# A change to a kernel

A Trainium2 kernel in Tile for eight cores. Each change is traced through the code before it is run; then its result is given, and at the end why.

## The inputs

From the reference program:

~~~python
kernel_name = 'mk_flamingo_gated_d1_seqx_r8_1a69ce'
~~~

The reference program's inputs, by name, type and shape, before any split over the cores:

~~~text
x: bfloat16 [128, 64, 128]
ctx_768: bfloat16 [128, 64, 96]
g_xattn: bfloat16 [1]
g_ffn: bfloat16 [1]
L0_xattn_g_x: bfloat16 [128]
L0_xattn_b_x: bfloat16 [128]
L0_xattn_g_c: bfloat16 [96]
L0_xattn_b_c: bfloat16 [96]
L0_xattn_Wq: bfloat16 [128, 1024]
L0_xattn_Wk: bfloat16 [96, 1024]
L0_xattn_Wv: bfloat16 [96, 1024]
L0_xattn_Wo: bfloat16 [1024, 128]
L0_ffn_router_w: bfloat16 [128, 14]
L0_ffn_w1: bfloat16 [14, 128, 256]
L0_ffn_b1: bfloat16 [14, 256]
L0_ffn_w2: bfloat16 [14, 256, 128]
L0_ffn_b2: bfloat16 [14, 128]
~~~

## The kernel

This version passes the check below. Parts that the changes do not touch are left out, as marked.

~~~python
import itertools
import ml_dtypes
import numpy as np
from contextlib import ExitStack
import concourse.bass as bass
import concourse.tile as tile
from concourse import mybir
from concourse.libnrt import PhysicalAddress, get_dma_mask_from_physical, logical_to_physical_core_id
BF = mybir.dt.bfloat16
FP16 = mybir.dt.float16
F32 = mybir.dt.float32
AF = mybir.ActivationFunctionType
ALU = mybir.AluOpType
AX = mybir.AxisListType
NG = 4
FLAGOP = ALU.is_lt
E = 14
CAP = 64
NS = E * CAP
EPS = 1e-5
def input_shard_spec():
    c = ("core_a", "core_b", "hbm")
    return {"x": (c, None, None), "ctx_768": (c, None, None)}
class VB:
    def __init__(self, shape, dtype):
        self.shape, self.dtype = shape, dtype
        self.bank, self.ap = None, None
class Op:
    __slots__ = ("eng", "cost", "fn", "r", "w", "vbs", "grp", "est", "deps", "act", "idx", "start", "end", "chosen", "key", "nd", "outs", "late", "wc", "mode")
class Sched:
    LAT = 190
    TICK0, TICK = 1930, 3413
    def __init__(self):
        self.ops, self.last_w, self.readers, self.ready = [], {}, {}, {}
        self.grp = 0
    def arrive(self, key, t):
        self.ready[key] = t
    def op(self, eng, cost, fn, r=(), w=(), act=None, key=None, mode=0, wc=None):
        o = Op()
        o.eng, o.cost, o.fn, o.r, o.w, o.act, o.mode = eng, cost, fn, list(r), list(w), act, mode
        o.wc = wc if wc is not None else 0 if isinstance(cost, dict) else cost / 0.515
        o.vbs = list({id(k): k for k in o.r + o.w if isinstance(k, VB)}.values())
        deps = set()
        for k in o.r:
            if k in self.last_w:
                deps.add(self.last_w[k])
            self.readers.setdefault(k, []).append(o)
        for k in o.w:
            if k in self.last_w:
                deps.add(self.last_w[k])
            deps.update(self.readers.get(k, []))
        for k in o.w:
            self.last_w[k] = o
            self.readers[k] = []
        deps.discard(o)
        o.deps, o.idx, o.grp, o.outs = deps, len(self.ops), self.grp, []
        o.est = key if key is not None else max(
            [d.est + 150 + (min(d.cost.values()) if isinstance(d.cost, dict) else d.cost) for d in deps if d.grp == o.grp] + [0])
        for d in deps:
            d.outs.append(o)
        self.ops.append(o)
        return o
    def tails(self):
        tail = {}
        for o in reversed(self.ops):
            tail[o] = (min(o.cost.values()) if isinstance(o.cost, dict) else o.cost) + 150 + max(
                [tail[x] for x in o.outs if x.grp == o.grp], default=0)
        top = max(tail[o] for o in self.ops if o.grp == 1)
        for o in self.ops:
            o.late = top - tail[o]
    def clock(self, cols, t):
        k = (t - self.TICK0) // self.TICK
        if cols.get(k - 1, 0) < 3060:
            return 1.61
        return 1.0 if cols.get(k - 2, 0) >= 3060 else 0.83
# ... lines 76 to 86 left out
        table, mode, cols = None, 0, {}
# ... lines 88 to 142 left out
    def best(self):
        self.tails()
        plans = [(self.place(*p)[0] or 1e9, p) for p in itertools.product((1500, 3000, 5000), (0.1, 0.2, 0.4), (1, 2), (False, True), (0, 200, 500))]
        plans.sort()
        print("plans", plans[:8])
        plans += [(self.place(*p, seed)[0] or 1e9, (*p, seed)) for _, p in plans[:4] for seed in range(1, 16)]
        plans.sort()
        print("plans", plans[:8])
        return self.place(*plans[0][1])
def kernel(tc: tile.TileContext, ins: dict, outs: list) -> None:
# ... lines 153 to 159 left out
    eoff_np = np.tile((np.arange(E) * CAP / 128.0), (128, 2)).astype(bf)
    cb_np = np.concatenate([np.triu(np.ones((128, 128)), 1).astype(bf), np.ones((128, 128), dtype=bf), eoff_np], axis=1)
    ch_np = np.concatenate([np.tile(np.arange(NS, dtype=np.float16), (128, 1)), np.eye(128, dtype=np.float16)], axis=1)
    p = np.arange(128, dtype=np.float32)[:, None]
    cf_np = np.concatenate([
        -p,
        np.tile(np.arange(14, 0, -1, dtype=np.float32), (128, 2)),
        np.eye(128, dtype=np.float32),
        np.tile(np.arange(E, dtype=np.float32) * CAP, (128, 2)),
# ... lines 169 to 175 left out
    with ExitStack() as es:
# ... lines 177 to 179 left out
        def sb(shape, dtype, name):
            if name not in made:
                made[name] = const.tile(shape, dtype, name=name)
            return made[name]
# ... lines 184 to 189 left out
        wk = sb([96, 1024], BF, "wk")
        wv = sb([96, 1024], BF, "wv")
        wo = sb([128, 8, 128], BF, "wo")
        w1 = sb([128, E, 256], BF, "w1")
        w1r = sb([128, E, 256], BF, "w1r")
        w1p = sb([128, E, 256], BF, "w1p")
        w2 = sb([128, E, 256], BF, "w2")
        mhalf = sb([128, 4], F32, "mhalf")
        ca = sb([128, 256], BF, "ca")
        cb = sb([128, 256 + 28], BF, "cb")
        ch = sb([128, NS + 128], FP16, "ch")
        cf = sb([128, 1 + 28 + 128 + 28], F32, "cf")
        gbx = sb([128, 2], BF, "gbx")
        gbc = sb([96, 2], BF, "gbc")
        gates = sb([128, 2], BF, "gates")
        rwb = sb([128, E], BF, "rwb")
        rwc = sb([128, E], F32, "rwc")
        b2b = sb([128, 7, 128], BF, "b2b")
        tg = sb([128, 2], F32, "tg")
        wqT = sb([128, 8, 128], BF, "wqT")
        wkT = sb([128, 8, 96], BF, "wkT")
        wvT = sb([128, 8, 96], BF, "wvT")
        Mw = sb([128, 16, 96], BF, "Mw")
        Ww = sb([96, 16, 128], BF, "Ww")
        rv = sb([128, 8], BF, "rv")
        cvec = sb([128, 128], F32, "cvec")
        rcall = sb([128, NG, 4, 4, 2], BF, "rcall")
        over = sb([128, NG, 2, E], F32, "over")
        ident, blk1s = ca[:, 0:128], ca[:, 128:256]
        tri, ones, eoff = cb[:, 0:128], cb[:, 128:256], cb[:, 256:284]
        iotaP, identH = ch[:, 0:NS], ch[:, NS:NS + 128]
        pneg = cf[:, 0:1]
        desc = cf[:, 1:29].rearrange("p (t e) -> p t e", t=2)
        identF = cf[:, 29:157]
        eoffF = cf[:, 157:185].rearrange("p (t e) -> p t e", t=2)
        nc.gpsimd.memset(mhalf[:], -0.5)
        nc.gpsimd.memset(first[:], 0.0)
        w1src = ins["L0_ffn_w1"][:, :, :]
        with nc.allow_non_contiguous_dma(reason="small vectors"):
            nc.sync.dma_start(out=wq[:], in_=ins["L0_xattn_Wq"][:, :])
            nc.scalar.dma_start(out=xs[:, 0], in_=xr[:, 0])
            nc.sync.dma_start(out=ca[:], in_=ca_d[:, :])
            nc.scalar.dma_start(out=wk[:], in_=ins["L0_xattn_Wk"][:, :])
            nc.sync.dma_start(out=cs[:, 0:2], in_=cr[:, 0:2])
# ... lines 234 to 236 left out
            nc.scalar.dma_start(out=gbx[:, 1:2], in_=ins["L0_xattn_b_x"][:].rearrange("(p o) -> p o", o=1))
            nc.sync.dma_start(out=wv[:], in_=ins["L0_xattn_Wv"][:, :])
            nc.sync.dma_start(out=wo[:], in_=ins["L0_xattn_Wo"][:, :].rearrange("(k p) d -> p k d", p=128))
            nc.sync.dma_start(out=xs[:, 1:NG], in_=xr[:, 1:NG])
            nc.sync.dma_start(out=cs[:, 2:8], in_=cr[:, 2:8])
# ... lines 242 to 254 left out
        S = Sched()
        for k, t in (("start", 488), ("pad", 5050), ("pstart", 1975), ("wq", 3150), ("x0", 3350), ("ca", 3530), ("wk", 4130), ("c0", 4420), ("gbx", 5300), ("gbc", 4600),
                     ("wv", 5200), ("wo", 6700), ("x1", 7300), ("c1", 8100), ("gates", 8500), ("rwb", 8700), ("cb", 8900), ("cf", 9200), ("w1", 12000),
                     ("w1r", 14800), ("ch", 15600), ("b1", 15700), ("w2", 18300), ("b2", 19600)):
            S.arrive(k, t)
        def vb(shape, dtype=F32):
            return VB(shape, dtype)
        PEC = 0.515
        def copy(dst, src_fn, vbk, w, n, r=(), bf_psum=False, scale=None, key=None):
            def fn(e):
                s = src_fn()
                if e == "act":
                    nc.scalar.activation(dst, s, AF.Copy if scale is None else AF.Identity,
                                         **({} if scale is None else {"scale": scale}))
                elif scale is None:
                    nc.vector.tensor_copy(dst, s)
                else:
                    nc.vector.tensor_scalar(dst, s, scale, None, ALU.mult)
            ex = 0 if scale is None else 95
            S.op(("act", "dve"), {"act": 55 + n / 1.2 + ex, "dve": 68 + n / (1.92 if bf_psum else 0.96) + ex * 0.6}, fn,
                 r=[vbk, *r], w=[w], key=key)
        def mms(cols, calls, r, w, cost=None, key=None, mode=0, wc=None):
            def fn(e):
                for c in calls:
                    c()
            S.op("pe", cost if cost is not None else cols * PEC + 3, fn, r=r, w=w, key=key, mode=mode, wc=wc if wc is not None else cols)
        def dve(cost, fn, r, w, key=None):
            S.op("dve", cost, lambda e: fn(), r=r, w=w, key=key)
        def pool(cost, fn, r, w, key=None):
            S.op("pool", cost, lambda e: fn(), r=r, w=w, key=key)
        def act(cost, fn, r, w, table=None, key=None):
            S.op("act", cost, lambda e: fn(), r=r, w=w, act=table, key=key)
        def ln_stats(views, mv, i0, rkeys, w, cost, key=None):
            sts = [sb([128, 6], F32, f"st_{w}_{i}") for i in range(len(views))]
            def f():
                for v, st in zip(views, sts):
                    nc.vector.bn_stats(st[:], v)
                for i, st in enumerate(sts):
                    nc.vector.bn_aggr(mv[:, i0 + i], st[:])
            dve(cost, f, rkeys, [w], key=key)
        def setup_front():
            wz = sb([128, 512], BF, "wz")
            dve(274, lambda: nc.vector.memset(wz[:], 0.0), ["start"], ["wz"], key=-9000)
            wb = vb([128, 512])
            S.op("pe", 1589, lambda e: [nc.tensor.matmul(wb.ap[:], wz[:, 0:128], wz[:], start=True, stop=True) for _ in range(6)], r=["wz"], w=[wb], key=-9000)
            wd = sb([128, 1], F32, "wd")
            dve(70, lambda: nc.vector.tensor_copy(wd[:], wb.ap[:, 0:1]), [wb], ["wd"], key=1000)
            act(200, lambda: nc.scalar.activation(tg[:], gates[:], AF.Tanh), ["gates"], ["tg"], "exp", key=4000)
            for nm, src, dst, n in (("q", wq, wqT, 128), ("k", wk, wkT, 96)):
                for i in range(2):
                    b = vb([128, 4, n], BF)
                    mms(4 * n, [(lambda b=b, k=k, src=src, n=n, i=i: nc.tensor.transpose(b.ap[:, k], src[:, (4 * i + k) * 128:(4 * i + k + 1) * 128],
                                                                                        ident[0:n, 0:n])) for k in range(4)],
                        ["ca", "w" + nm], [b], key=0, wc=4 * n * n / 128)
                    copy(dst[:, 4 * i:4 * i + 4], lambda b=b: b.ap[:], b, f"{nm}T{i}", 4 * n, bf_psum=True, key=0)
            pad = vb([128, 512])
            S.op("pe", 3 * 263, lambda e: [nc.tensor.matmul(pad.ap[:], wz[:, 0:128], wz[:], start=True, stop=True) for _ in range(3)], r=["wz", "pad"], w=[pad], key=-9000, wc=1536)
            for q in range(4):
                b = vb([128, 4, 96])
                heads = [h for h in range(16) if h % 2 == q % 2][(q // 2) * 4:(q // 2) * 4 + 4]
                def f(e, b=b, heads=heads):
                    for i, h in enumerate(heads):
                        lo = (h % 2) * 64
                        nc.tensor.matmul(b.ap[:, i], wqT[lo:lo + 64, h // 2], wkT[lo:lo + 64, h // 2], start=True, stop=True)
                S.op("pe", 4 * 48 * PEC + 60, f, r=[f"qT{q // 2}", f"kT{q // 2}"], w=[b], key=0, mode=2, wc=192)
                copy(Mw[:, heads[0]:heads[-1] + 1:2], lambda b=b: b.ap[:], b, f"M{q}", 384, key=0)
        def setup_back():
            b = vb([128, 8, 96], BF)
            mms(8 * 96, [(lambda b=b, k=k: nc.tensor.transpose(b.ap[:, k], wv[:, k * 128:(k + 1) * 128], ident[0:96, 0:96]))
                          for k in range(8)], ["ca", "wv"], [b], key=9000, wc=576)
            copy(wvT[:], lambda b=b: b.ap[:], b, "vT", 768, bf_psum=True, key=9000)
            for q in range(4):
                b = vb([96, 4, 128])
                heads = [h for h in range(16) if h % 2 == q % 2][(q // 2) * 4:(q // 2) * 4 + 4]
                def f(e, b=b, heads=heads):
                    for i, h in enumerate(heads):
                        lo = (h % 2) * 64
                        nc.tensor.matmul(b.ap[:, i], wvT[lo:lo + 64, h // 2], wo[lo:lo + 64, h // 2], start=True, stop=True)
                S.op("pe", 4 * 64 * PEC + 60, f, r=["vT", "wo"], w=[b], key=9500, mode=2, wc=256)
                copy(Ww[:, heads[0]:heads[-1] + 1:2], lambda b=b: b.ap[:], b, f"W{q}", 512, r=["gbcF"], scale=gbcF[:, 0:1], key=9500)
            b = vb([128, 8])
            mms(0, [(lambda b=b, k=k: nc.tensor.matmul(b.ap[:, k:k + 1], wv[:, k * 128:(k + 1) * 128], gbc[:, 1:2], start=True, stop=True))
                    for k in range(8)], ["wv", "gbc"], [b], cost=450, key=4000)
            copy(rv[:], lambda b=b: b.ap[:], b, "rv", 8, key=4000)
            b2 = vb([128, 128])
            mms(1024, [(lambda b2=b2, k=k: nc.tensor.matmul(b2.ap[:], rv[:, k:k + 1].to_broadcast([128, 128]), wo[:, k], start=(k == 0), stop=(k == 7)))
                       for k in range(8)], ["rv", "wo"], [b2], key=4000)
            dve(260, lambda: nc.vector.tensor_scalar(cvec[:], b2.ap[:], tg[:, 0:1], None, ALU.mult), [b2, "tg"], ["cvec"], key=4000)
            rwf = sb([128, E], F32, "rwf")
            dve(90, lambda: nc.vector.tensor_copy(rwf[:], rwb[:]), ["rwb"], ["rwf"], key=6000)
            b3 = vb([128, E])
            mms(14, [lambda: nc.tensor.matmul(b3.ap[:], ones, rwb[:], start=True, stop=True)], ["rwb", "cb"], [b3], key=6000)
            dve(120, lambda: nc.vector.scalar_tensor_tensor(rwc[:], b3.ap[:], -1.0 / 128, rwf[:], op0=ALU.mult, op1=ALU.add),
                [b3, "rwf"], ["rwc"], key=6000)
        gbcF = sb([96, 1], F32, "gbcF")
        gbxF = sb([128, 2], F32, "gbxF")
        def setup_w1():
            for e in range(E):
                S.op(("pool", "dve"), {"pool": 625, "dve": 210}, lambda g, e=e: (nc.gpsimd if g == "pool" else nc.vector).tensor_tensor(
                    w1p[0:127, e], w1[0:127, e], w1r[0:127, e], op=ALU.subtract), r=["w1", "w1r"], w=[f"w1p{e}"], key=12000 + 300 * e)
        def setup_small():
            pool(120, lambda: nc.gpsimd.tensor_copy(gbcF[:], gbc[:, 0:1]), ["gbc"], ["gbcF"], key=0)
            pool(120, lambda: nc.gpsimd.tensor_copy(gbxF[:], gbx[:]), ["gbx"], ["gbxF"], key=0)
        G = {}
        def attn(g):
            xk, ck = ("x0", "c0") if g == 0 else ("x1", "c1")
            n, p2 = f"g{g}", f"p{g % 2}"
            mv = sb([128, 4, 2], F32, n + "mv")
            ve = sb([128, 4], F32, n + "ve")
# ... lines 364 to 366 left out
            ln_stats(xv, mv, 0, [xk], n + "mvx", 555)
            dve(70, lambda: nc.vector.tensor_scalar(ve[:, 0:2], mv[:, 0:2, 1], 1 + EPS, EPS * EPS, ALU.mult, ALU.add), [n + "mvx"], [n + "vex"])
            if g == 0:
                pool(664, lambda: nc.gpsimd.tensor_tensor(rs[:, 0:2], ve[:, 0:2], mhalf[:, 0:2], op=ALU.pow), [n + "vex"], [n + "rsx"])
            ln_stats(cv, mv, 2, [ck], n + "mvc", 490, key=None if g else 2500)
            dve(70, lambda: nc.vector.tensor_scalar(ve[:, 2:4], mv[:, 2:4, 1], 1.0, EPS, ALU.mult, ALU.add), [n + "mvc"], [n + "vec"])
            if g == 0:
                pool(664, lambda: nc.gpsimd.tensor_tensor(rs[:, 2:4], ve[:, 2:4], mhalf[:, 2:4], op=ALU.pow), [n + "vec"], [n + "rsc"])
            else:
                pool(983, lambda: nc.gpsimd.tensor_tensor(rs[:], ve[:], mhalf[:], op=ALU.pow), [n + "vex", n + "vec"], [n + "rsx", n + "rsc"])
            xn = sb([128, 2, 128], BF, n + "xn")
            cn = sb([128, 2, 96], BF, n + "cn")
            for u in range(2):
                for (dst, src, i, nm, c0) in ((xn, xv[u], u, "x", 225), (cn, cv[u], 2 + u, "c", 215)):
                    S.op(("dve", "pool") if g else "dve", {"dve": c0, "pool": c0 + 500} if g else c0,
                         lambda e, dst=dst, src=src, i=i, u=u: (nc.gpsimd if e == "pool" else nc.vector).tensor_scalar(
                             dst[:, u], src, mv[:, i, 0:1], rs[:, i:i + 1], ALU.subtract, ALU.mult),
                         r=[f"{n}rs{nm}"], w=[f"{n}{nm}n{u}"], key=None if g or nm == "c" else -500)
            xres = sb([128, 2, 128], F32, n + "xres")
            for u in range(2):
                pool(385, lambda u=u: nc.gpsimd.tensor_tensor(xres[:, u], xs[:, g, u * 128:(u + 1) * 128], cvec[:], op=ALU.add),
                     [xk, "cvec"], [n + f"xres{u}"], key=6000)
            tpx, tpc = vb([128, 2, 128], BF), vb([96, 2, 128], BF)
            mms(256, [(lambda u=u: nc.tensor.transpose(tpx.ap[:, u], xn[:, u], ident)) for u in range(2)], ["ca", n + "xn0", n + "xn1"], [tpx],
                key=None if g else -500)
            xT = sb([128, 256], BF, n + "xT")
            cT = sb([96, 256], BF, n + "cT")
            def f(e):
                src = tpx.ap[:].rearrange("p t n -> p (t n)")
                if e == "act":
                    nc.scalar.activation(xT[:], src, AF.Identity, bias=gbxF[:, 1:2], scale=gbxF[:, 0:1])
                else:
                    nc.vector.tensor_scalar(xT[:], src, gbxF[:, 0:1], gbxF[:, 1:2], ALU.mult, ALU.add)
            S.op(("act", "dve"), {"act": 460, "dve": 320}, f, r=[tpx, "gbxF"], w=[n + "xT"], key=None if g else -500)
            mms(256, [(lambda u=u: nc.tensor.transpose(tpc.ap[:, u], cn[:, u], ident)) for u in range(2)], ["ca", n + "cn0", n + "cn1"], [tpc])
            copy(cT[:], lambda: tpc.ap[:].rearrange("p t n -> p (t n)"), tpc, n + "cT", 256, r=["gbcF"], scale=gbcF[:, 0:1])
            A = sb([96, 16, 256], BF, p2 + "A")
            for hp in range(8):
                b = vb([96, 2, 256])
                mms(512, [(lambda b=b, j=j, h=2 * hp + j: nc.tensor.matmul(b.ap[:, j], Mw[:, h], xT[:], start=True, stop=True)) for j in range(2)],
                    [n + "xT"] + [f"M{(hp // 4) * 2 + j}" for j in range(2)], [b])
                copy(A[:, 2 * hp:2 * hp + 2], lambda b=b: b.ap[:], b, f"{p2}A{hp}", 512)
            Gt = sb([96, 16, 256], BF, p2 + "G")
            for hh in range(2):
                for u in range(2):
                    s_ = vb([128, 8, 64])
                    def f(e, s_=s_, hh=hh, u=u):
                        for v in range(2):
                            bt = 2 * u + v
                            nc.tensor.matmul(s_.ap[v * 64:(v + 1) * 64], cT[:, bt * 64:(bt + 1) * 64],
                                             A[:, hh * 8:(hh + 1) * 8].rearrange("p h (t n) -> p h t n", t=2)[:, :, :, bt * 32:(bt + 1) * 32],
                                             start=True, stop=True, tile_position=(0, v * 64))
                    S.op("pe", 216, f, wc=384, r=[n + "cT"] + [f"{p2}A{hh * 4 + i}" for i in range(4)], w=[s_], mode=1)
                    pt = sb([128, 8, 64], BF, f"{p2}pt{hh}{u}")
                    act(480, lambda s_=s_, pt=pt: nc.scalar.activation(pt[:], s_.ap[:], AF.Exp, scale=0.125), [s_], [f"{p2}pt{hh}{u}"], "exp")
                    sm = vb([128, 4, 2])
                    mms(0, [(lambda sm=sm, pt=pt, q=q: nc.tensor.matmul(sm.ap[:, q], pt[:, 2 * q:2 * q + 2].rearrange("p a b -> p (a b)"),
                                                                       blk1s[:, 0:128:64], start=True, stop=True)) for q in range(4)],
                        ["ca", f"{p2}pt{hh}{u}"], [sm], cost=78, wc=8)
                    rc = rcall[:, g, hh * 2 + u]
                    def f(rc=rc, sm=sm):
                        with nc.allow_low_precision(reason="one rounding of the softmax factor"):
                            nc.vector.reciprocal(rc, sm.ap[:])
                    dve(118, f, [sm], [f"{n}rc{hh}{u}"])
                    bc = vb([128, 8, 64], BF)
                    mms(0, [(lambda bc=bc, rc=rc, q=q, v=v: nc.tensor.transpose(
                        bc.ap[v * 64:(v + 1) * 64, 2 * q:2 * q + 2].rearrange("p a b -> p (a b)"), rc[:, q, v:v + 1].to_broadcast([128, 64]), ident,
                        tile_position=(0, v * 64))) for q in range(4) for v in range(2)],
                        ["ca", f"{n}rc{hh}{u}"], [bc], cost=266, mode=1, wc=512)
                    pn = sb([128, 8, 64], BF, f"{p2}pn{hh}{u}")
                    dve(340, lambda pn=pn, pt=pt, bc=bc: nc.vector.tensor_tensor(pn[:], pt[:], bc.ap[:], op=ALU.mult),
                        [bc, f"{p2}pt{hh}{u}"], [f"{p2}pn{hh}{u}"])
                    gb = [vb([96, 8, 64]) for _ in range(2)]
                    def f(e, gb=gb, pn=pn, u=u):
                        for v in range(2):
                            nc.tensor.matmul(gb[v].ap[:], cn[v * 64:(v + 1) * 64, u], pn[v * 64:(v + 1) * 64], start=True, stop=True)
                    S.op("pe", 265, f, wc=512, r=[f"{n}cn{u}", f"{p2}pn{hh}{u}"], w=gb, mode=2)
                    for v in range(2):
                        bt = 2 * u + v
                        copy(Gt[:, hh * 8:(hh + 1) * 8].rearrange("p h (t n) -> p h t n", t=2)[:, :, :, bt * 32:(bt + 1) * 32],
                             lambda b=gb[v]: b.ap[:].rearrange("p h (t n) -> p h t n", t=2), gb[v], f"{p2}G{hh}{bt}", 512)
            x1 = sb([128, 2, 128], F32, n + "x1")
            for u in range(2):
                b = vb([128, 128])
                for hh in range(2):
                    mms(8 * 128, [(lambda b=b, h=h, u=u: nc.tensor.matmul(b.ap[:], Gt[:, h, u * 128:(u + 1) * 128], Ww[:, h], start=(h == 0), stop=(h == 15)))
                                  for h in range(hh * 8, hh * 8 + 8)],
                        [f"{p2}G{hh}{bt}" for bt in range(4)] + [f"W{hh * 2 + j}" for j in range(2)], [b])
                dve(265, lambda b=b, u=u: nc.vector.scalar_tensor_tensor(x1[:, u], b.ap[:], tg[:, 0:1], xres[:, u], op0=ALU.mult, op1=ALU.add),
                    [b, "tg", n + f"xres{u}"], [f"{n}x1{u}"])
            G[g] = x1
        def moe(g):
            n, p2 = f"g{g}", f"p{g % 2}"
            x1 = G[g]
            pht = vb([128, 2, 128])
            for u in range(2):
                mms(256, [lambda u=u: nc.tensor.transpose(pht.ap[:, u], x1[:, u], identF)], [f"{n}x1{u}", "cf"], [pht])
            hT = sb([128, 2, 128], F32, n + "hT")
            copy(hT[:], lambda: pht.ap[:], pht, n + "hT", 256)
            pl = vb([128, 2, 16])
            mms(112, [(lambda u=u: nc.tensor.matmul(pl.ap[:, u, 0:E], hT[:, u], rwc[:], start=True, stop=True)) for u in range(2)],
                [n + "hT", "rwc"], [pl], cost=410)
            mv = sb([128, 2, 2], F32, n + "mvh")
# ... lines 470 to 474 left out
            dve(150, lambda: [nc.vector.bn_aggr(mv[:, u], sts[u][:]) for u in range(2)], [f"{n}sth{u}" for u in range(2)], [n + "mvh"])
            dve(72, lambda: nc.vector.tensor_scalar(ve[:], mv[:, :, 1], 1.0, EPS, ALU.mult, ALU.add), [n + "mvh"], [n + "veh"])
            pool(670, lambda: nc.gpsimd.tensor_tensor(rs[:], ve[:], mhalf[:, 0:2], op=ALU.pow), [n + "veh"], [n + "rsh"])
            hb = sb([128, 2, 128], BF, n + "hb")
            pool(60, lambda: nc.gpsimd.memset(hb[:, :, 127:128], 1.0), ["pstart"], [n + "hb1s"], key=0)
            for u in range(2):
                S.op(("pool", "dve"), {"pool": 760, "dve": 258}, lambda e, u=u: (nc.gpsimd if e == "pool" else nc.vector).tensor_scalar(
                    hb[:, u, 0:127], x1[:, u, 0:127], mv[:, u, 0:1], rs[:, u:u + 1], ALU.subtract, ALU.mult), r=[n + "rsh"], w=[f"{n}hb{u}"])
            m, d, key = sb([128, 2], F32, n + "m"), sb([128, 2, E], F32, n + "d"), sb([128, 2, E], F32, n + "key")
            km, oh = sb([128, 2], F32, n + "km"), sb([128, 2, E], BF, n + "oh")
            bcast = lambda t: t[:].unsqueeze(2).to_broadcast([128, 2, E])
            dve(98, lambda: nc.vector.tensor_reduce(m[:], pl.ap[:, :, 0:E], axis=AX.X, op=ALU.max), [pl], [n + "m"])
            dve(98, lambda: nc.vector.tensor_tensor(d[:], pl.ap[:, :, 0:E], bcast(m), op=ALU.subtract), [pl, n + "m"], [n + "d"])
            dve(98, lambda: nc.vector.scalar_tensor_tensor(key[:], d[:], 0.0, desc, op0=ALU.is_ge, op1=ALU.mult), [n + "d", "cf"], [n + "key"])
            dve(98, lambda: nc.vector.tensor_reduce(km[:], key[:], axis=AX.X, op=ALU.max), [n + "key"], [n + "km"])
            dve(98, lambda: nc.vector.tensor_tensor(oh[:], desc, bcast(km), op=ALU.is_equal), [n + "km", "cf"], [n + "oh"])
            pr = vb([128, 2, E])
            def f(e):
                nc.tensor.matmul(pr.ap[:].rearrange("p t e -> p (t e)"), ones, eoff, start=True, stop=False)
                nc.tensor.matmul(pr.ap[:].rearrange("p t e -> p (t e)"), tri, oh[:].rearrange("p t e -> p (t e)"), start=False, stop=False)
                nc.tensor.matmul(pr.ap[:, 1], ones, oh[:, 0], start=False, stop=True)
            S.op("pe", 60, f, r=[n + "oh", "cb"], w=[pr])
            pos, slot, slot16 = sb([128, 2, E], F32, n + "pos"), sb([128, 2], F32, n + "slot"), sb([128, 2], FP16, n + "slot16")
            dve(98, lambda: nc.vector.tensor_tensor(pos[:], pr.ap[:], oh[:], op=ALU.mult), [pr, n + "oh"], [n + "pos"])
            dve(98, lambda: nc.vector.tensor_reduce(slot[:], pos[:], axis=AX.X, op=ALU.add), [n + "pos"], [n + "slot"])
            dve(70, lambda: nc.vector.tensor_copy(slot16[:], slot[:]), [n + "slot"], [n + "slot16"])
            pool(190, lambda: nc.gpsimd.tensor_tensor(over[:, g], pos[:], eoffF, op=ALU.subtract), [n + "pos", "cf"], [n + "over"])
            P = sb([128, 2, NS], BF, p2 + "P")
            for u in range(2):
                dve(365, lambda u=u: nc.vector.tensor_scalar(P[:, u], iotaP, slot[:, u:u + 1], None, ALU.is_equal), [n + "slot", "ch"], [f"{p2}P{u}"])
            psb = vb([128, 256], FP16)
            mms(256, [(lambda u=u: nc.tensor.transpose(psb.ap[:, u * 128:(u + 1) * 128], slot16[:, u:u + 1].to_broadcast([128, 128]), identH))
                      for u in range(2)], [n + "slot16", "ch"], [psb])
            sbc = sb([128, 256], FP16, n + "sbc")
            def f(e):
                if e == "act":
                    nc.scalar.activation(sbc[:], psb.ap[:], AF.Identity, bias=pneg)
                else:
                    nc.vector.tensor_scalar(sbc[:], psb.ap[:], pneg, None, ALU.add)
            S.op(("act", "dve"), {"act": 360, "dve": 260}, f, r=[psb, "cf"], w=[n + "sbc"])
            PT = sb([128, 7, 256], BF, p2 + "PT")
# ... lines 516 to 528 left out
            XT = sb([128, NS], BF, p2 + "XT")
            H = NS // 2
# ... lines 531 to 539 left out
                    def f(e, b=b, hh=hh, f_=f_):
                        for i in range(7):
                            ee = hh * 7 + i
                            nc.tensor.matmul(b.ap[:, i * CAP:(i + 1) * CAP], w1p[:, ee, f_::2], XT[:, ee * CAP:(ee + 1) * CAP], start=True, stop=True)
# ... lines 544 to 546 left out
            Y = sb([128, 7, 128], BF, p2 + "Y")
            for ci, (c0, cn_) in enumerate(((0, 3), (3, 4))):
                b = vb([128, cn_, 128])
                def f(e, b=b, c0=c0, cn_=cn_):
                    for c in range(c0, c0 + cn_):
                        for f_ in range(2):
                            for e2 in range(2):
                                ee = 2 * c + e2
                                nc.tensor.matmul(b.ap[e2 * 64:(e2 + 1) * 64, c - c0], hid[:, f_, ee * CAP:(ee + 1) * CAP], w2[:, ee, f_ * 128:(f_ + 1) * 128],
                                                 start=(f_ == 0), stop=(f_ == 1), tile_position=(0, e2 * 64))
# ... lines 557 to 566 left out
        POOL, SP = mybir.EngineType.Pool, mybir.EngineType.SP
        def send(cc, gs):
            for arm in tc.SwitchCoreId([POOL], n=512):
                me = arm.logical % 8
                root = logical_to_physical_core_id(arm.logical - me, arm.node_id_4, trn_type="TRN2")
                mask = get_dma_mask_from_physical(arm.pa.phys, root)
                mask = sum(1 << e for e in [e for e in range(16) if mask >> e & 1][:8])
                pa = PhysicalAddress.from_phys(root)
                for g in gs:
                    src, dst = (osb[:, g], gath[:, me, g]) if g < NG else (first[:], firsts[:, me])
                    cc.remote_dma_fused([bass.RemoteDMATransfer(
                        dma_engine_mask=mask, srcs=[src],
                        dsts=[bass.Dst(dst, rid=pa.rid, pnc=pa.pnc, write_sem=cc.sems[g].sem)])])
        def store(cc, g):
            for arm in tc.SwitchCoreId([POOL, SP], n=512):
                if arm.logical % 8 == 0:
                    cc.wait_inc(cc.sems[g], 64, acquire=[gath[:, :, g]])
                    if g == NG - 1:
                        cc.wait_inc(cc.sems[NG], 64, acquire=[firsts[:]])
                    nc.sync.dma_start(out=outr[g], in_=gath[:, :, g])
        fl = sb([1, 3], mybir.dt.int32, "fl")
        def guard(gs):
# ... lines 589 to 595 left out
            pool(300, lambda: nc.gpsimd.tensor_scalar(okr, rcall[:, g0:g1], 1e-30, None, ALU.is_ge), rk, ["okr" + k])
            dve(65 + n * 34, lambda: nc.vector.scalar_tensor_tensor(okr, rcall[:, g0:g1], 1e25, okr, op0=ALU.is_le, op1=ALU.mult), rk, ["okr" + k])
            pool(300, lambda: nc.gpsimd.tensor_scalar(oko, over[:, g0:g1], CAP - 0.5, None, ALU.is_le), [f"g{g}over" for g in gs], ["oko" + k])
            def f():
                with nc.allow_low_precision(reason="counts up to 240 are exact"):
                    nc.vector.tensor_reduce(cnt[:], ok[:], axis=AX.X, op=ALU.add)
            dve(65 + n * 62, f, ["okr" + k, "oko" + k], ["cnt" + k])
            b = vb([1, 1])
            mms(0, [lambda: nc.tensor.matmul(b.ap[:], cnt[:], ones[:, 0:1], start=True, stop=True)], ["cnt" + k, "cb"], [b], cost=60)
            dve(70, lambda: nc.vector.tensor_scalar(flag, b.ap[:], 128.0 * 60 * n - 0.5, None, FLAGOP), [b], ["flag" + k])
        def slow(g):
            n = f"g{g}"
            t0 = lambda shape, dtype, name: sb(shape, dtype, "z" + name)
            bank = [0]
            def ps(shape, dtype=F32):
                bank[0] = (bank[0] + 1) % 8
                return psum.tile(shape, dtype, name=f"b{bank[0]}")
            xT, cT, cn, xres = made[n + "xT"], made[n + "cT"], made[n + "cn"], made[n + "xres"]
            A = w1r[0:96, 0:8].rearrange("p h (b f) -> p h b f", b=4)
            Gz = t0([96, 16, 256], BF, "G")
            for hh in range(2):
                for hp in range(4):
                    b = ps([96, 2, 256])
                    for j in range(2):
                        nc.tensor.matmul(b[:, j], Mw[:, hh * 8 + 2 * hp + j], xT[:], start=True, stop=True)
                    for j in range(2):
                        nc.vector.tensor_copy(A[:, 2 * hp + j].rearrange("p b (t n) -> p t b n", t=2), b[:, j].rearrange("p (t b n) -> p t b n", t=2, b=4))
                for u in range(2):
                    b = ps([128, 8, 64])
                    for h in range(8):
                        for v in range(2):
                            nc.tensor.matmul(b[v * 64:(v + 1) * 64, h], A[:, h, 2 * u + v], cT[:, (2 * u + v) * 64:(2 * u + v + 1) * 64],
                                             start=True, stop=True, tile_position=(0, v * 64))
                    mx, sm = t0([128, 8], F32, "mx"), t0([128, 8], F32, "sm")
                    ex = t0([128, 8, 64], F32, "ex")
                    nc.vector.tensor_reduce(mx[:], b[:], axis=AX.X, op=ALU.max)
                    nc.vector.tensor_tensor(ex[:], b[:], mx[:].unsqueeze(2).to_broadcast([128, 8, 64]), op=ALU.subtract)
                    nc.scalar.activation(ex[:], ex[:], AF.Exp, scale=0.125)
                    nc.vector.tensor_reduce(sm[:], ex[:], axis=AX.X, op=ALU.add)
                    nc.vector.reciprocal(sm[:], sm[:])
                    pn = t0([128, 8, 2, 64], BF, "pn")
                    for k in range(2):
                        nc.vector.tensor_tensor(pn[:, :, k], ex[:], sm[:].unsqueeze(2).to_broadcast([128, 8, 64]), op=ALU.mult)
                    b = ps([128, 8, 128], BF)
                    for h in range(8):
                        nc.tensor.transpose(b[:, h], pn[:, h].rearrange("p a b -> p (a b)"), ident)
                    pT = t0([128, 8, 128], BF, "pT")
                    nc.vector.tensor_copy(pT[:], b[:])
                    for v in range(2):
                        b = ps([96, 8, 64])
                        lo = v * 64
                        nc.tensor.matmul(b[:], cn[lo:lo + 64, u], pT[lo:lo + 64, :, lo:lo + 64], start=True, stop=True)
                        bt = 2 * u + v
                        nc.vector.tensor_copy(Gz[:, hh * 8:(hh + 1) * 8].rearrange("p h (t n) -> p h t n", t=2)[:, :, :, bt * 32:(bt + 1) * 32],
                                              b[:].rearrange("p h (t n) -> p h t n", t=2))
            x1, hf, mv = t0([128, 2, 128], F32, "x1"), t0([128, 2, 128], F32, "hf"), t0([128, 2, 2], F32, "mv")
            hT, hTb, hb = t0([128, 2, 128], F32, "hT"), t0([128, 256], BF, "hTb"), t0([128, 2, 128], BF, "hb")
            ve, rs, st = t0([128, 2], F32, "ve"), t0([128, 2], F32, "rs"), t0([128, 2, 6], F32, "st")
            lg, m, d, key, km, oh = (t0([128, 2, E], F32, "lg"), t0([128, 2], F32, "m"), t0([128, 2, E], F32, "d"), t0([128, 2, E], F32, "key"),
                                     t0([128, 2], F32, "km"), t0([128, 2, E], F32, "oh"))
            bcast = lambda t: t[:].unsqueeze(2).to_broadcast([128, 2, E])
            for u in range(2):
                b = ps([128, 128])
                for h in range(16):
                    nc.tensor.matmul(b[:], Gz[:, h, u * 128:(u + 1) * 128], Ww[:, h], start=(h == 0), stop=(h == 15))
                nc.vector.scalar_tensor_tensor(x1[:, u], b[:], tg[:, 0:1], xres[:, u], op0=ALU.mult, op1=ALU.add)
                nc.vector.bn_stats(st[:, u], x1[:, u])
                nc.vector.bn_aggr(mv[:, u], st[:, u])
            nc.vector.tensor_scalar(ve[:], mv[:, :, 1], 1.0, EPS, ALU.mult, ALU.add)
            nc.gpsimd.tensor_tensor(rs[:], ve[:], mhalf[:, 0:2], op=ALU.pow)
            nc.gpsimd.memset(hb[:, :, 127:128], 1.0)
            bx, bl, bh = ps([128, 2, 128]), ps([128, 2, 16]), ps([128, 2, 128], BF)
            for u in range(2):
                nc.tensor.transpose(bx[:, u], x1[:, u], identF)
                nc.vector.tensor_scalar(hb[:, u, 0:127], x1[:, u, 0:127], mv[:, u, 0:1], rs[:, u:u + 1], ALU.subtract, ALU.mult)
                nc.tensor.transpose(bh[:, u], hb[:, u], ident)
            nc.vector.tensor_copy(hT[:], bx[:])
            nc.vector.tensor_copy(hTb[:], bh[:].rearrange("p t n -> p (t n)"))
            for u in range(2):
                nc.tensor.matmul(bl[:, u, 0:E], hT[:, u], rwc[:], start=True, stop=True)
            nc.vector.tensor_copy(lg[:], bl[:, :, 0:E])
            nc.vector.tensor_reduce(m[:], lg[:], axis=AX.X, op=ALU.max)
            nc.vector.tensor_tensor(d[:], lg[:], bcast(m), op=ALU.subtract)
            nc.vector.scalar_tensor_tensor(key[:], d[:], 0.0, desc, op0=ALU.is_ge, op1=ALU.mult)
            nc.vector.tensor_reduce(km[:], key[:], axis=AX.X, op=ALU.max)
            nc.vector.tensor_tensor(oh[:], desc, bcast(km), op=ALU.is_equal)
            nc.vector.tensor_tensor(d[:], d[:], bcast(rs), op=ALU.mult)
            nc.scalar.activation(d[:], d[:], AF.Exp)
            nc.vector.tensor_reduce(m[:], d[:], axis=AX.X, op=ALU.add)
            nc.vector.reciprocal(m[:], m[:])
            nc.vector.tensor_tensor(oh[:], oh[:], bcast(m), op=ALU.mult)
            acc = t0([128, 2, 128], F32, "acc")
            nc.vector.memset(acc[:], 0.0)
            for e in range(E):
                hid, yb = t0([128, 2, 256], BF, "hid"), t0([128, 2, 128], F32, "yb")
                b, y = ps([128, 2, 256]), ps([128, 2, 128])
                for f_ in range(2):
                    nc.tensor.matmul(b[:, f_], w1p[:, e, f_::2], hTb[:], start=True, stop=True)
                nc.scalar.activation(hid[:], b[:], AF.Gelu)
                for u in range(2):
                    for f_ in range(2):
                        nc.tensor.matmul(y[:, u], hid[:, f_, u * 128:(u + 1) * 128], w2[:, e, f_ * 128:(f_ + 1) * 128], start=(f_ == 0), stop=(f_ == 1))
                for u in range(2):
                    nc.vector.tensor_tensor(yb[:, u], y[:, u], made["zb2"][:, e], op=ALU.add)
                    nc.vector.scalar_tensor_tensor(acc[:, u], yb[:, u], oh[:, u, e:e + 1], acc[:, u], op0=ALU.mult, op1=ALU.add)
            for u in range(2):
                nc.vector.scalar_tensor_tensor(osb[:, g, u * 128:(u + 1) * 128], acc[:, u], tg[:, 1:2], x1[:, u], op0=ALU.mult, op1=ALU.add)
        def redo():
            any_ = nc.values_load(bad[0:1, 0:1], engines=list(eng.values()), min_val=0, max_val=1)
            with tc.If(any_ > 0, preferred_fallthrough_block=False):
                b2f = w1[:, 0:7].rearrange("p a (b f) -> p (a b) f", b=2)
                nc.gpsimd.dma_start(out=b2f, in_=ins["L0_ffn_b2"][:, :].partition_broadcast(128))
                made["zb2"] = b2f
                for g in range(NG):
                    slow(g)
# ... lines 711 to 727 left out
        _, order = S.best()
# ... lines 729 to 731 left out
        def send_early(i, gs):
            early.append((nc.values_load(fl[0:1, i:i + 1], engines=[POOL], min_val=0, max_val=1), gs))
            with tc.If(early[i][0] < 1, preferred_fallthrough_block=True):
                send(cc, gs)
        with tc.manual_schedule(engines=set(eng.values())), tc.collective(replica_groups=[list(range(8))], shared_outs=[gath[:], firsts[:]], sems=NG + 1) as cc:
            for o in order:
                for v in o.vbs:
                    if v.ap is None:
                        v.ap = psum.tile(v.shape, v.dtype, name=f"b{v.bank}")
# ... lines 741 to 752 left out
~~~

## The check

Each version is built for the chip and then run in the instruction-level simulator with its race detector on. The run must end, and the outputs must be finite and agree with the reference within bounds. A version can fail by a data race, a semaphore race, a deadlock, NaN or inf, wrong values, a read of memory that it has not written, or a refusal by the build. The simulator fills memory that was never written with NaN and refuses most reads of bytes that still belong to an earlier tile. Tile gives a tile its slot at its first write; tiles of one tag take their slots in the order in which the code first writes them, while other ready work may be reordered; a deadlock over slots is found when the kernel is built. The race detector takes semaphore waits and drains, with what follows from them, as order. Queue order serves between TensorE's matmuls and transposes, except in the row-tile case below; on another engine it does not order a compute instruction's write after an earlier compute instruction's read, whatever the distance. It also counts as data races, when nothing orders them, two engines on one PSUM bank and 32-partition quadrant, reads included; two matmuls from different row tiles of one tiling mode into one bank and quadrant; and two Pool instructions in which different Q7 cores both read or both write the same 16 partitions, the cores being counted from each operand's start partition. A wait on an engine's compute instruction covers its earlier compute instructions. Most reads of SBUF or PSUM bytes last written under another tensor's name are refused, padding included.

## Change 1, to the kernel above

~~~diff
--- before.py
+++ after.py
@@ -210,7 +210,9 @@
         wkT = sb([128, 8, 96], BF, "wkT")
         wvT = sb([128, 8, 96], BF, "wvT")
         Mw = sb([128, 16, 96], BF, "Mw")
-        Ww = sb([96, 16, 128], BF, "Ww")
+        wvg = sb([96, 1024], BF, "wvg")
+        W64 = sb([128, 8, 128], BF, "W64")
+        W32 = sb([128, 4, 128], BF, "W32")
         rv = sb([128, 8], BF, "rv")
         cvec = sb([128, 128], F32, "cvec")
         rcall = sb([128, NG, 4, 4, 2], BF, "rcall")
@@ -319,19 +321,28 @@
                 S.op("pe", 4 * 48 * PEC + 60, f, r=[f"qT{q // 2}", f"kT{q // 2}"], w=[b], key=0, mode=2, wc=192)
                 copy(Mw[:, heads[0]:heads[-1] + 1:2], lambda b=b: b.ap[:], b, f"M{q}", 384, key=0)
         def setup_back():
+            dve(340, lambda: nc.vector.tensor_scalar(wvg[:], wv[:], gbcF[:, 0:1], None, ALU.mult), ["wv", "gbcF"], ["wvg"], key=9000)
             b = vb([128, 8, 96], BF)
-            mms(8 * 96, [(lambda b=b, k=k: nc.tensor.transpose(b.ap[:, k], wv[:, k * 128:(k + 1) * 128], ident[0:96, 0:96]))
-                          for k in range(8)], ["ca", "wv"], [b], key=9000, wc=576)
+            mms(8 * 96, [(lambda b=b, k=k: nc.tensor.transpose(b.ap[:, k], wvg[:, k * 128:(k + 1) * 128], ident[0:96, 0:96]))
+                         for k in range(8)], ["ca", "wvg"], [b], key=9000, wc=576)
             copy(wvT[:], lambda b=b: b.ap[:], b, "vT", 768, bf_psum=True, key=9000)
-            for q in range(4):
-                b = vb([96, 4, 128])
-                heads = [h for h in range(16) if h % 2 == q % 2][(q // 2) * 4:(q // 2) * 4 + 4]
-                def f(e, b=b, heads=heads):
-                    for i, h in enumerate(heads):
+            for q in range(2):
+                b = vb([128, 4, 128])
+                def f(e, b=b, q=q):
+                    for h in range(8 * q, 8 * q + 8):
                         lo = (h % 2) * 64
-                        nc.tensor.matmul(b.ap[:, i], wvT[lo:lo + 64, h // 2], wo[lo:lo + 64, h // 2], start=True, stop=True)
-                S.op("pe", 4 * 64 * PEC + 60, f, r=["vT", "wo"], w=[b], key=9500, mode=2, wc=256)
-                copy(Ww[:, heads[0]:heads[-1] + 1:2], lambda b=b: b.ap[:], b, f"W{q}", 512, r=["gbcF"], scale=gbcF[:, 0:1], key=9500)
+                        nc.tensor.matmul(b.ap[lo:lo + 64, h // 2 - 4 * q], wvT[lo:lo + 64, h // 2, 0:64], wo[lo:lo + 64, h // 2],
+                                         start=True, stop=True, tile_position=(lo, lo))
+                S.op("pe", 290, f, r=["vT", "wo"], w=[b], key=9500, mode=3, wc=512)
+                copy(W64[:, 4 * q:4 * q + 4], lambda b=b: b.ap[:], b, f"W{q}", 512, key=9500)
+            b = vb([128, 4, 128])
+            def f(e, b=b):
+                for h in range(16):
+                    lo, r = (h % 2) * 64, (h % 4) * 32
+                    nc.tensor.matmul(b.ap[r:r + 32, h // 4], wvT[lo:lo + 64, h // 2, 64:96], wo[lo:lo + 64, h // 2],
+                                     start=True, stop=True, tile_position=(lo, r))
+            S.op("pe", 500, f, r=["vT", "wo"], w=[b], key=9500, mode=4, wc=1024)
+            copy(W32[:], lambda b=b: b.ap[:], b, "W2", 512, key=9500)
             b = vb([128, 8])
             mms(0, [(lambda b=b, k=k: nc.tensor.matmul(b.ap[:, k:k + 1], wv[:, k * 128:(k + 1) * 128], gbc[:, 1:2], start=True, stop=True))
                     for k in range(8)], ["wv", "gbc"], [b], cost=450, key=4000)
@@ -406,7 +417,9 @@
                 mms(512, [(lambda b=b, j=j, h=2 * hp + j: nc.tensor.matmul(b.ap[:, j], Mw[:, h], xT[:], start=True, stop=True)) for j in range(2)],
                     [n + "xT"] + [f"M{(hp // 4) * 2 + j}" for j in range(2)], [b])
                 copy(A[:, 2 * hp:2 * hp + 2], lambda b=b: b.ap[:], b, f"{p2}A{hp}", 512)
-            Gt = sb([96, 16, 256], BF, p2 + "G")
+            G64 = sb([128, 8, 256], BF, p2 + "G")
+            G32 = sb([128, 4, 256], BF, p2 + "H")
+            pnu = [sb([128, 16, 64], BF, f"{p2}pn{u}") for u in range(2)]
             for hh in range(2):
                 for u in range(2):
                     s_ = vb([128, 8, 64])
@@ -433,25 +446,38 @@
                         bc.ap[v * 64:(v + 1) * 64, 2 * q:2 * q + 2].rearrange("p a b -> p (a b)"), rc[:, q, v:v + 1].to_broadcast([128, 64]), ident,
                         tile_position=(0, v * 64))) for q in range(4) for v in range(2)],
                         ["ca", f"{n}rc{hh}{u}"], [bc], cost=266, mode=1, wc=512)
-                    pn = sb([128, 8, 64], BF, f"{p2}pn{hh}{u}")
-                    dve(340, lambda pn=pn, pt=pt, bc=bc: nc.vector.tensor_tensor(pn[:], pt[:], bc.ap[:], op=ALU.mult),
+                    dve(340, lambda hh=hh, u=u, pt=pt, bc=bc: nc.vector.tensor_tensor(pnu[u][:, hh * 8:(hh + 1) * 8], pt[:], bc.ap[:], op=ALU.mult),
                         [bc, f"{p2}pt{hh}{u}"], [f"{p2}pn{hh}{u}"])
-                    gb = [vb([96, 8, 64]) for _ in range(2)]
-                    def f(e, gb=gb, pn=pn, u=u):
+                    gb = vb([128, 4, 2, 2, 32])
+                    def f(e, gb=gb, hh=hh, u=u):
                         for v in range(2):
-                            nc.tensor.matmul(gb[v].ap[:], cn[v * 64:(v + 1) * 64, u], pn[v * 64:(v + 1) * 64], start=True, stop=True)
-                    S.op("pe", 265, f, wc=512, r=[f"{n}cn{u}", f"{p2}pn{hh}{u}"], w=gb, mode=2)
+                            for k in range(2):
+                                nc.tensor.matmul(gb.ap[k * 64:(k + 1) * 64, :, :, v], cn[v * 64:(v + 1) * 64, u, 0:64],
+                                                 pnu[u][v * 64:(v + 1) * 64, hh * 8 + k:(hh + 1) * 8:2].rearrange("p h (t n) -> p h t n", t=2),
+                                                 start=True, stop=True, tile_position=(v * 64, k * 64))
+                    S.op("pe", 160, f, r=[f"{n}cn{u}", f"{p2}pn{hh}{u}"], w=[gb], mode=3, wc=512)
+                    copy(G64[:, hh * 4:(hh + 1) * 4].rearrange("p h (t m) -> p h t m", t=2)[:, :, :, u * 64:(u + 1) * 64],
+                         lambda b=gb: b.ap[:].rearrange("p h t v n -> p h t (v n)"), gb, f"{p2}G{hh}{u}", 512)
+            for u in range(2):
+                gb = vb([128, 4, 2, 2, 32])
+                def f(e, gb=gb, u=u):
                     for v in range(2):
-                        bt = 2 * u + v
-                        copy(Gt[:, hh * 8:(hh + 1) * 8].rearrange("p h (t n) -> p h t n", t=2)[:, :, :, bt * 32:(bt + 1) * 32],
-                             lambda b=gb[v]: b.ap[:].rearrange("p h (t n) -> p h t n", t=2), gb[v], f"{p2}G{hh}{bt}", 512)
+                        for k in range(4):
+                            nc.tensor.matmul(gb.ap[k * 32:(k + 1) * 32, :, :, v], cn[v * 64:(v + 1) * 64, u, 64:96],
+                                             pnu[u][v * 64:(v + 1) * 64, k::4].rearrange("p h (t n) -> p h t n", t=2),
+                                             start=True, stop=True, tile_position=(v * 64, k * 32))
+                S.op("pe", 270, f, r=[f"{n}cn{u}", f"{p2}pn0{u}", f"{p2}pn1{u}"], w=[gb], mode=4, wc=1024)
+                copy(G32[:].rearrange("p h (t m) -> p h t m", t=2)[:, :, :, u * 64:(u + 1) * 64],
+                     lambda b=gb: b.ap[:].rearrange("p h t v n -> p h t (v n)"), gb, f"{p2}H{u}", 512)
             x1 = sb([128, 2, 128], F32, n + "x1")
+            parts = [(G64, W64, k) for k in range(8)] + [(G32, W32, k) for k in range(4)]
             for u in range(2):
                 b = vb([128, 128])
-                for hh in range(2):
-                    mms(8 * 128, [(lambda b=b, h=h, u=u: nc.tensor.matmul(b.ap[:], Gt[:, h, u * 128:(u + 1) * 128], Ww[:, h], start=(h == 0), stop=(h == 15)))
-                                  for h in range(hh * 8, hh * 8 + 8)],
-                        [f"{p2}G{hh}{bt}" for bt in range(4)] + [f"W{hh * 2 + j}" for j in range(2)], [b])
+                for i in range(3):
+                    mms(4 * 128, [(lambda b=b, k=k, u=u: nc.tensor.matmul(b.ap[:], parts[k][0][:, parts[k][2], u * 128:(u + 1) * 128], parts[k][1][:, parts[k][2]],
+                                                                         start=(k == 0), stop=(k == 11)))
+                                  for k in range(i * 4, i * 4 + 4)],
+                        [f"{p2}G{i}{w}" if i < 2 else f"{p2}H{w}" for w in range(2)] + [f"W{i}"], [b])
                 dve(265, lambda b=b, u=u: nc.vector.scalar_tensor_tensor(x1[:, u], b.ap[:], tg[:, 0:1], xres[:, u], op0=ALU.mult, op1=ALU.add),
                     [b, "tg", n + f"xres{u}"], [f"{n}x1{u}"])
             G[g] = x1
@@ -612,7 +638,7 @@
                 return psum.tile(shape, dtype, name=f"b{bank[0]}")
             xT, cT, cn, xres = made[n + "xT"], made[n + "cT"], made[n + "cn"], made[n + "xres"]
             A = w1r[0:96, 0:8].rearrange("p h (b f) -> p h b f", b=4)
-            Gz = t0([96, 16, 256], BF, "G")
+            Z64, Z32 = t0([128, 8, 256], BF, "G"), t0([128, 4, 256], BF, "H")
             for hh in range(2):
                 for hp in range(4):
                     b = ps([96, 2, 256])
@@ -642,12 +668,14 @@
                     pT = t0([128, 8, 128], BF, "pT")
                     nc.vector.tensor_copy(pT[:], b[:])
                     for v in range(2):
-                        b = ps([96, 8, 64])
-                        lo = v * 64
-                        nc.tensor.matmul(b[:], cn[lo:lo + 64, u], pT[lo:lo + 64, :, lo:lo + 64], start=True, stop=True)
-                        bt = 2 * u + v
-                        nc.vector.tensor_copy(Gz[:, hh * 8:(hh + 1) * 8].rearrange("p h (t n) -> p h t n", t=2)[:, :, :, bt * 32:(bt + 1) * 32],
-                                              b[:].rearrange("p h (t n) -> p h t n", t=2))
+                        lo, bt = v * 64, 2 * u + v
+                        for (Z, w, c0) in ((Z64, 2, 0), (Z32, 4, 64)):
+                            b, m = ps([128, 8 // w, 64]), 128 // w
+                            for k in range(w):
+                                nc.tensor.matmul(b[k * m:(k + 1) * m], cn[lo:lo + 64, u, c0:c0 + m], pT[lo:lo + 64, k::w, lo:lo + 64],
+                                                 start=True, stop=True, tile_position=(lo, k * m))
+                            nc.vector.tensor_copy(Z[:, hh * (8 // w):(hh + 1) * (8 // w)].rearrange("p h (t n) -> p h t n", t=2)[:, :, :, bt * 32:(bt + 1) * 32],
+                                                  b[:].rearrange("p h (t n) -> p h t n", t=2))
             x1, hf, mv = t0([128, 2, 128], F32, "x1"), t0([128, 2, 128], F32, "hf"), t0([128, 2, 2], F32, "mv")
             hT, hTb, hb = t0([128, 2, 128], F32, "hT"), t0([128, 256], BF, "hTb"), t0([128, 2, 128], BF, "hb")
             ve, rs, st = t0([128, 2], F32, "ve"), t0([128, 2], F32, "rs"), t0([128, 2, 6], F32, "st")
@@ -656,8 +684,8 @@
             bcast = lambda t: t[:].unsqueeze(2).to_broadcast([128, 2, E])
             for u in range(2):
                 b = ps([128, 128])
-                for h in range(16):
-                    nc.tensor.matmul(b[:], Gz[:, h, u * 128:(u + 1) * 128], Ww[:, h], start=(h == 0), stop=(h == 15))
+                for k, (Z, W, c) in enumerate([(Z64, W64, c) for c in range(8)] + [(Z32, W32, c) for c in range(4)]):
+                    nc.tensor.matmul(b[:], Z[:, c, u * 128:(u + 1) * 128], W[:, c], start=(k == 0), stop=(k == 11))
                 nc.vector.scalar_tensor_tensor(x1[:, u], b[:], tg[:, 0:1], xres[:, u], op0=ALU.mult, op1=ALU.add)
                 nc.vector.bn_stats(st[:, u], x1[:, u])
                 nc.vector.bn_aggr(mv[:, u], st[:, u])
~~~

### Trace

**Step 1. The diff, hunk by hunk.**
- Constants: `Ww` [96,16,128] goes; `wvg` [96,1024], `W64` [128,8,128] and `W32` [128,4,128] come, all BF.
- `setup_back`: `gbcF` scaling moves into `wvg`; the W matmuls become two banks packed as 64-partition halves and one bank packed as 32-partition quarters.
- `attn` buffers: `Gt` becomes `G64` and `G32`; four `pn` tiles become two `pnu` tiles.
- `attn` G matmuls: two banks, one per `v`, become one `gb = vb([128, 4, 2, 2, 32])`; a further loop over `u` fills `G32` through another such bank.
- `attn` output: sixteen K=96 matmuls become twelve K=128 matmuls, keyed by `W0`, `W1`, `W2`.
- `slow`: `Gz` becomes `Z64` and `Z32`, with PSUM tiles taken per `v` and per width.

**Step 2. SBUF space.**
Per partition the constants lose 4096 bytes and gain 2048 + 2048 + 1024 = 5120. Each `p2` loses 8192 for `Gt` and gains 4096 + 2048. The `pn` storage is 4 × 1024 before and 2 × 2048 after. `zG` shrinks likewise. The total falls, so space is no issue.

**Step 3. `wvg` and the transposes.**
Who writes `wvg` before it is read? The `tensor_scalar(wvg[:], wv[:], gbcF[:, 0:1], ...)` writes all 96 × 1024 elements under key `wvg`, and the transposes list `"wvg"`. `gbcF` is produced under its own key and listed in the reads. Both SBUF operands start at partition 0. `rv` still uses unscaled `wv` with `gbc[:, 1:2]`, as before. The dependency closes on the `wvg` keys.

**Step 4. W64 matmuls, by row tile.**
For q=0, h=0: lo=0, input rows 0–63, output partitions 0–63, slot 0. For h=1: lo=64, rows 64–127, output 64–127, slot 0. For h=7: lo=64, slot 3. For q=1, h=15: lo=64, slot 7−4=3. Do two row tiles reach one quadrant? Row tile 0 writes only quadrants 0 and 1; row tile 64 writes only quadrants 2 and 3, since `b.ap[lo:lo + 64, ...]` uses the same `lo` as the operands. They stay apart. Each bank is 4 × 128 fp32 = 2 KiB.

**Step 5. W32 matmuls.**
h=0: row 0, output 0–31. h=1: row 64, output 32–63. h=2: row 0, output 64–95. h=3: row 64, output 96–127. h=15: row 64, output 96–127, slot 3. Each quadrant always meets one row tile, because h%4 fixes h%2. No clash here. The stationary `wvT[lo:lo+64, h//2, 64:96]` is 64 × 32, with row 0/64 and column 0/32/64/96 matching the operand starts. The Trainium skill's TensorE page sets tile positions in 32-strips tied to those starts, and these agree; whether the builder accepts a 64 × 32 tile is not stated there.

**Step 6. The new G64 matmuls in `attn`.**
The old code had `gb = [vb([96, 8, 64]) for _ in range(2)]`, and each `v` wrote `gb[v]`, so rows 0–63 and 64–127 had separate banks. The new line writes `gb.ap[k * 64:(k + 1) * 64, :, :, v]` with `tile_position=(v * 64, k * 64)`. The shape is 4·2·2·32 = 512 fp32, exactly one bank. The trips are:
- v=0, k=0: row tile 0, output partitions 0–63, quadrants 0 and 1.
- v=0, k=1: row tile 0, partitions 64–127, quadrants 2 and 3.
- v=1, k=0: row tile 64, partitions 0–63, quadrants 0 and 1.
- v=1, k=1: row tile 64, partitions 64–127, quadrants 2 and 3.

Does the disjoint `v` column index save it? Trips 1 and 3 share a bank and quadrants 0 and 1, and come from different row tiles of one 64 × 64 tiling mode. The skill's PSUM page says two such TensorE writes into one bank × quadrant raise the collision, and that software must synchronise them; the guard unit is bank × quadrant, not address. Different columns therefore give no protection.

**Step 7. Is there any order between trips 1 and 3?**
All four matmuls are issued in one `f` under a single `S.op("pe", ...)`. The only instruction between trips 1 and 3 is another PE matmul. No other engine's instruction, and so no semaphore wait on the first write, stands between them. Queue order between TensorE instructions is the remaining candidate, and the check excludes it across row tiles. A dependency tracker that sees only one PSUM tile and one engine supplies queue order as well. Nothing printed orders the pair, and this holds for hh=0 and 1, u=0 and 1, and every g.

**Step 8. The G32 matmuls.**
For u=0: v=0, k=0 uses row tile 0 into partitions 0–31; v=1, k=0 uses row tile 64 into the same partitions 0–31 of the same `gb`. The last pair, k=3, meets in partitions 96–127. The same overlap appears, in a 64 × 32 mode.

**Step 9. Values and shapes of the same code.**
Are the heads aligned? `hh * 8 + k:(hh + 1) * 8:2` gives heads hh·8+2i+k in slot hh·4+i = h//2, partition half h%2, as in `W64`. `k::4` gives slot h//4 and quarter h%4, as in `W32`. The destination column is t·128 + u·64 + v·32 + n, the old bt·32 layout. In the output loop, i=0 uses `G64` slots 0–3 with `W0`, i=1 uses slots 4–7 with `W1`, and i=2 uses `G32` with `W2`; start is at k=0 and stop at k=11. Every slot is written under the listed keys first. The arithmetic agrees, so no wrong value is expected beyond bf16 rounding of `wvg`. Each start flag clears bits only, and each output is written once, so data of the other `v` survives.

**Step 10. `slow`.**
`b, m = ps([128, 8 // w, 64]), 128 // w` sits inside the loop over `v`, so each PSUM tile receives one `lo` only. For w=2 that is k=0,1; for w=4 it is k=0..3. This path keeps row tiles in separate tiles. The later `lg, m, d` assignment overwrites `m` before any use as a tile.

**Step 11. Weighing.**
The scheduler's treatment of modes 3 and 4 (in `place`) is left out; on the printed lines it can decide when an op is issued, not separate matmuls inside one `f`. A refusal of the 64 × 32 tile remains a small possibility. The finding of steps 6 and 7 is met in the first group's attention on every schedule: matmuls from row tiles 0 and 64 into one bank and quadrant with nothing ordering them. The forecast is a data race.

Verdict before the run: it fails with a data race (chance of passing: 5 in 100).

### Result

The version failed with a data race.

~~~text
concourse.bass_interp.WorkerRaceCondition: Worker process crashed during simulation: 1 (exit code 1), 2 (exit code 1), 3 (exit code 1), 4 (exit code 1), 5 (exit code 1), 6 (exit code 1), 7 (exit code 1), 8 (exit code 1)
Worker 1 raised bass_rust.PsumBankConflict: PSUM bank conflict (core 0): PE WRITE(b1_678) and the earlier PE WRITE(b1_678) both use PSUM bank 1, partitions 0-31, and nothing orders them: the earlier instruction is PE instruction #330 and engine PE is only synchronized with PE instructions through #264. PSUM collision: two Tensor Engine matmuls from different row tiles (stationary operands at SBUF partitions 0 and 64, tiling mode 64x64) write the same PSUM bank quadrant (partitions 0-63 and 0-63) without ordering. The PE array runs different row tiles of one tiling mode concurrently; on trn2 th [cut]
Prior Instruction I-679 :  PE Matmult wait:S[DVE_88]>=74 out=[dt.float32@b1_678_set:[[512, 64], [64, 8], [1, 32]]] in=[dt.bfloat16@p0pn0_185_set:[[1024, 64], [128, 4], [1, 64]], dt.bfloat16@g0cn_178_set:[[192, 64], [1, 64]]] start_tensor_calc=True stop_tensor_calc=True tile_size=(64, 64) tile_position=(0, 0) ldweights=False  layer=timed_kernel
Current Instruction I-681 :  PE Matmult out=[dt.float32@b1_678_set+32:[[512, 64], [64, 8], [1, 32]]] in=[dt.bfloat16@p0pn0_185_set+65536:[[1024, 64], [128, 4], [1, 64]], dt.bfloat16@g0cn_178_set+12288:[[192, 64], [1, 64]]] start_tensor_calc=True stop_tensor_calc=True tile_size=(64, 64) tile_position=(64, 0) ldweights=False  layer=timed_kernel
Prior Instruction Traceback:
File "kernel.py", line 770, in kernel
o.fn(o.chosen)
File "kernel.py", line 455, in f
nc.tensor.matmul(gb.ap[k * 64:(k + 1) * 64, :, :, v], cn[v * 64:(v + 1) * 64, u, 0:64],
~~~

## Trying a fix

Steps 6 and 7 found this: I-679 and I-681 are its v=0, k=0 and v=1, k=0 matmuls, stationary partitions 0 and 64, both in `b1_678`, partitions 0-63. One bank per `v` separates them; step 8's `G32` matmuls need the same. The message is cut after the rule.

~~~diff
--- before.py
+++ after.py
@@ -449,25 +449,29 @@
                     dve(340, lambda hh=hh, u=u, pt=pt, bc=bc: nc.vector.tensor_tensor(pnu[u][:, hh * 8:(hh + 1) * 8], pt[:], bc.ap[:], op=ALU.mult),
                         [bc, f"{p2}pt{hh}{u}"], [f"{p2}pn{hh}{u}"])
-                    gb = vb([128, 4, 2, 2, 32])
+                    gb = [vb([128, 4, 2, 32]) for _ in range(2)]
                     def f(e, gb=gb, hh=hh, u=u):
                         for v in range(2):
                             for k in range(2):
-                                nc.tensor.matmul(gb.ap[k * 64:(k + 1) * 64, :, :, v], cn[v * 64:(v + 1) * 64, u, 0:64],
+                                nc.tensor.matmul(gb[v].ap[k * 64:(k + 1) * 64], cn[v * 64:(v + 1) * 64, u, 0:64],
                                                  pnu[u][v * 64:(v + 1) * 64, hh * 8 + k:(hh + 1) * 8:2].rearrange("p h (t n) -> p h t n", t=2),
                                                  start=True, stop=True, tile_position=(v * 64, k * 64))
-                    S.op("pe", 160, f, r=[f"{n}cn{u}", f"{p2}pn{hh}{u}"], w=[gb], mode=3, wc=512)
-                    copy(G64[:, hh * 4:(hh + 1) * 4].rearrange("p h (t m) -> p h t m", t=2)[:, :, :, u * 64:(u + 1) * 64],
-                         lambda b=gb: b.ap[:].rearrange("p h t v n -> p h t (v n)"), gb, f"{p2}G{hh}{u}", 512)
-            for u in range(2):
-                gb = vb([128, 4, 2, 2, 32])
+                    S.op("pe", 160, f, r=[f"{n}cn{u}", f"{p2}pn{hh}{u}"], w=gb, mode=3, wc=512)
+                    for v in range(2):
+                        bt = 2 * u + v
+                        copy(G64[:, hh * 4:(hh + 1) * 4].rearrange("p h (t n) -> p h t n", t=2)[:, :, :, bt * 32:(bt + 1) * 32],
+                             lambda b=gb[v]: b.ap[:], gb[v], f"{p2}G{hh}{bt}", 256)
+            for u in range(2):
+                gb = [vb([128, 4, 2, 32]) for _ in range(2)]
                 def f(e, gb=gb, u=u):
                     for v in range(2):
                         for k in range(4):
-                            nc.tensor.matmul(gb.ap[k * 32:(k + 1) * 32, :, :, v], cn[v * 64:(v + 1) * 64, u, 64:96],
+                            nc.tensor.matmul(gb[v].ap[k * 32:(k + 1) * 32], cn[v * 64:(v + 1) * 64, u, 64:96],
                                              pnu[u][v * 64:(v + 1) * 64, k::4].rearrange("p h (t n) -> p h t n", t=2),
                                              start=True, stop=True, tile_position=(v * 64, k * 32))
-                S.op("pe", 270, f, r=[f"{n}cn{u}", f"{p2}pn0{u}", f"{p2}pn1{u}"], w=[gb], mode=4, wc=1024)
-                copy(G32[:].rearrange("p h (t m) -> p h t m", t=2)[:, :, :, u * 64:(u + 1) * 64],
-                     lambda b=gb: b.ap[:].rearrange("p h t v n -> p h t (v n)"), gb, f"{p2}H{u}", 512)
+                S.op("pe", 270, f, r=[f"{n}cn{u}", f"{p2}pn0{u}", f"{p2}pn1{u}"], w=gb, mode=4, wc=1024)
+                for v in range(2):
+                    bt = 2 * u + v
+                    copy(G32[:].rearrange("p h (t n) -> p h t n", t=2)[:, :, :, bt * 32:(bt + 1) * 32],
+                         lambda b=gb[v]: b.ap[:], gb[v], f"{p2}H{bt}", 256)
             x1 = sb([128, 2, 128], F32, n + "x1")
             parts = [(G64, W64, k) for k in range(8)] + [(G32, W32, k) for k in range(4)]
@@ -478,5 +482,5 @@
                                                                          start=(k == 0), stop=(k == 11)))
                                   for k in range(i * 4, i * 4 + 4)],
-                        [f"{p2}G{i}{w}" if i < 2 else f"{p2}H{w}" for w in range(2)] + [f"W{i}"], [b])
+                        [f"{p2}G{i}{w}" if i < 2 else f"{p2}H{w}" for w in range(4)] + [f"W{i}"], [b])
                 dve(265, lambda b=b, u=u: nc.vector.scalar_tensor_tensor(x1[:, u], b.ap[:], tg[:, 0:1], xres[:, u], op0=ALU.mult, op1=ALU.add),
                     [b, "tg", n + f"xres{u}"], [f"{n}x1{u}"])
~~~

Each `gb[v]` now meets one row tile, and its four keys per bank group reach the output matmuls. SBUF use is unchanged; each G operation holds two PSUM banks, as before the change. Each copy moves 4·2·32 = 256 columns of written data. The left-out placement must find two banks for modes 3 and 4 as well, and later 64 × 32 matmuls may show a fault hidden so far. A pass is likely. Chance of passing: 85 in 100.

The patched version passed the check.

The run confirms that giving `gb[v]` to each row tile, in the `G64` and `G32` loops alike, removes the race; the patched version was not run on a chip. It cures the fault without added waits between the matmuls. That the two tiles of `gb` get different banks rests on the left-out placement; the pass agrees with it. It gives up holding both `v` in one bank with one copy: each group now fills 12 PSUM tiles, each with its own copy, for `G64` and `G32`, where the change had 6. The `G32` hunks were not tested alone. The twelve output matmuls stay.

## Why change 1 failed

The deciding rule stands in the message and in the Trainium skill's PSUM page: different row tiles of one tiling mode may not write one bank and quadrant unordered, whatever the columns. Before the change, each `v` wrote its own `gb[v]`, so the two row tiles never shared a bank.

A chip would likely be harmed too: the PSUM page measured error 1004 at four or more columns per matmul, and these write 256.

The trace in hindsight. The forecast was right. Steps 6 and 7 decided it. Step 8's second overlap, in `G32`, was never reported, since the run stopped earlier; the patched version removes it together with the first. The patched version still uses `tile_position=(v * 64, k * 32)`, so 64 × 32 tiles are accepted by build and simulator, which settles the doubt of step 5. It leaves the `W64` and `W32` matmuls of `setup_back` as they were and passed, which agrees with the quadrant counts of steps 4 and 5. Step 11 named the left-out `place` but did not rest on it.

To carry over. When matmuls are packed by `tile_position`, list for each PSUM bank and quadrant the row offsets that write it: if two of one tiling mode differ with nothing but queue order between them, separate columns do not help. Give the row tiles separate banks, or separate quadrants of one bank as `W64` and `W32` do, or order the writes.
